# Per-channel squeeze-expand MLP with folded batch norms and sigmoid gate

A Trainium2 kernel in raw Bass, and a series of changes to it. Each change is traced through the code, then its result is given.

The kernel takes the 512 batch rows in two halves of two 128-row tiles and, for each of 64 channels, multiplies by W1, applies a folded norm and relu, multiplies by W2, applies a second folded norm and a sigmoid. The sync queue loads x pieces into `slots` and weight lots into four `raw` buffers; GpSimd multiplies the lots by the norm scales, the tensor engine transposes them, and the scalar engine copies them into `wt`. In the squeeze phase the tensor engine also transposes x, four matmul banks rotate, and the vector engine accumulates four 128-wide chunks in `h`. In the expand phase the vector engine adds the shifts held in `spread`, writes the result over `slots`, and the scalar engine applies the sigmoid and stores. Counting semaphores order the engines, with many of the awaited values computed by `products`, `turns`, `items`, `lots` or `spreads`.

## The reference

~~~python
import numpy as np
import jax
import jax.numpy as jnp
def _softmax(x, axis=-1):
    return jax.nn.softmax(x, axis=axis)
def _gelu(x):
    return jax.nn.gelu(x, approximate=True)
def _silu(x):
    return jax.nn.silu(x)
def _sigmoid(x):
    return jax.nn.sigmoid(x)
def _layernorm(x, axis=-1, eps=1e-05):
    m = jnp.mean(x, axis=axis, keepdims=True)
    v = jnp.var(x, axis=axis, keepdims=True)
    return (x - m) / jnp.sqrt(v + eps)
def _scatter_add(tgt, idx, src, axis=0):
    return tgt.at[idx].add(src)
def _segment_sum(src, seg, n):
    return jax.ops.segment_sum(src, seg, n)
kernel_name = 'mk_rec_standalone_d1_rec_r8_756f7b'
def setup_inputs(seed: int=0):
    np.random.seed(seed)
    _w = jnp.asarray
    def _rec_inputs():
        import jax
        import jax.numpy as jnp
        _rk = jax.random.key(seed)
        r_x = -7.10856e-05 + 0.999911 * jax.random.normal(jax.random.fold_in(_rk, 1), (512, 512, 64), jnp.float32)
        return r_x
    r_x = _rec_inputs()
    def _L0_rec_setup():
        import jax, jax.numpy as jnp
        import numpy as np
        B, DIM, C = (256, 512, 64)
        INTER = DIM // 4
        EPS = 1e-05
        key = jax.random.key(seed)
        ks = jax.random.split(key, 14)
        def n(k, shape, scale=0.05):
            return jax.random.normal(k, shape, dtype=jnp.float32) * scale
        return {'x': jax.random.normal(ks[0], (B, DIM, C), dtype=jnp.float32), 'W1': n(ks[1], (C, INTER, DIM)), 'b1': n(ks[2], (C, INTER)), 'g1': 1.0 + n(ks[3], (C, INTER)), 'be1': n(ks[4], (C, INTER)), 'm1': n(ks[5], (C, INTER)), 'v1': jax.random.uniform(ks[6], (C, INTER), dtype=jnp.float32, minval=0.5, maxval=1.5), 'W2': n(ks[7], (C, DIM, INTER)), 'b2': n(ks[8], (C, DIM)), 'g2': 1.0 + n(ks[9], (C, DIM)), 'be2': n(ks[10], (C, DIM)), 'm2': n(ks[11], (C, DIM)), 'v2': jax.random.uniform(ks[12], (C, DIM), dtype=jnp.float32, minval=0.5, maxval=1.5)}
    _L0_rec_all = _L0_rec_setup()
    _L0_rec_in = {k: v for k, v in _L0_rec_all.items() if k in ('W1', 'b1', 'g1', 'be1', 'm1', 'v1', 'W2', 'b2', 'g2', 'be2', 'm2', 'v2')}
    del _L0_rec_all
    return {'r_x': r_x, 'L0_rec_W1': _L0_rec_in['W1'], 'L0_rec_b1': _L0_rec_in['b1'], 'L0_rec_g1': _L0_rec_in['g1'], 'L0_rec_be1': _L0_rec_in['be1'], 'L0_rec_m1': _L0_rec_in['m1'], 'L0_rec_v1': _L0_rec_in['v1'], 'L0_rec_W2': _L0_rec_in['W2'], 'L0_rec_b2': _L0_rec_in['b2'], 'L0_rec_g2': _L0_rec_in['g2'], 'L0_rec_be2': _L0_rec_in['be2'], 'L0_rec_m2': _L0_rec_in['m2'], 'L0_rec_v2': _L0_rec_in['v2']}
def reference(r_x, L0_rec_W1, L0_rec_b1, L0_rec_g1, L0_rec_be1, L0_rec_m1, L0_rec_v1, L0_rec_W2, L0_rec_b2, L0_rec_g2, L0_rec_be2, L0_rec_m2, L0_rec_v2):
    import jax
    import jax.numpy as jnp
    def _L0_rec_ref(x, W1, b1, g1, be1, m1, v1, W2, b2, g2, be2, m2, v2):
        import jax, jax.numpy as jnp
        import numpy as np
        B, DIM, C = (256, 512, 64)
        INTER = DIM // 4
        EPS = 1e-05
        h = jnp.einsum('bdc,cid->bci', x, W1) + b1[None]
        h = (h - m1[None]) * (g1[None] * jax.lax.rsqrt(v1 + EPS)[None]) + be1[None]
        h = jax.nn.relu(h)
        y = jnp.einsum('bci,cdi->bcd', h, W2) + b2[None]
        y = (y - m2[None]) * (g2[None] * jax.lax.rsqrt(v2 + EPS)[None]) + be2[None]
        w = jax.nn.sigmoid(jnp.transpose(y, (0, 2, 1)))
        return w
    y = _L0_rec_ref(r_x, L0_rec_W1, L0_rec_b1, L0_rec_g1, L0_rec_be1, L0_rec_m1, L0_rec_v1, L0_rec_W2, L0_rec_b2, L0_rec_g2, L0_rec_be2, L0_rec_m2, L0_rec_v2)
    return y
_drawn_inputs = setup_inputs
def setup_inputs(seed=0):
    import zlib
    import numpy as np
    out = dict(_drawn_inputs(seed))
    spreads = {}
    factors = {'L0_rec_b1': 5.659,
     'L0_rec_g1': 4.965,
     'L0_rec_be1': 5.899,
     'L0_rec_m1': 5.697,
     'L0_rec_g2': 200.0,
     'L0_rec_be2': 24.268,
     'L0_rec_v2': 21.836}
    for name, (base, spread) in spreads.items():
        noise = np.random.default_rng([zlib.crc32(name.encode()), seed]).standard_normal(out[name].shape)
        drawn = base * np.exp(spread * noise) if base else spread * noise
        out[name] = jnp.asarray(drawn.astype(out[name].dtype))
    for name, factor in factors.items():
        out[name] = (out[name] * factor).astype(out[name].dtype)
    return out
~~~

## The kernel

This version passes the check below.

~~~python
import concourse.bass as bass
from concourse import mybir
from contextlib import ExitStack
def squeeze_expand_gate_kernel(nc, x, W1, b1, g1, be1, m1, v1, W2, b2, g2, be2, m2, v2, out):
    fp32, bf16 = mybir.dt.float32, mybir.dt.bfloat16
    ALU = mybir.AluOpType
    ACT = mybir.ActivationFunctionType
    P = nc.NUM_PARTITIONS
    EPS = 1e-5
    B, D, C = x.shape
    I = W1.shape[1]
    assert I == P and D % P == 0
    HALVES = 2
    TILES = B // (HALVES * P)
    CHUNKS = D // P
    BANK = 512
    GC = BANK // P
    GROUPS = C // GC
    LAST_T, LAST_J, LAST_G = TILES - 1, CHUNKS - 1, GROUPS - 1
    assert TILES == 2
    LOT = 2
    LOTS = GROUPS // LOT
    RAW = 4
    PIECES = 4
    LEAD = (LOT, RAW * LOT)
    PAIRS = C // 2
    PARTS = 3
    MM_BANKS = 4
    N_PHASE = CHUNKS * TILES * GROUPS
    N_ITEMS = CHUNKS * GROUPS
    with ExitStack() as ctx:
        def sb(name, shape, dt=fp32):
            return ctx.enter_context(nc.sbuf_tensor(name, shape, dt))
        def sem(name):
            return ctx.enter_context(nc.semaphore(name))
        h = sb("h", [P, C, TILES * P])
        wt = sb("wt", [P, C * P])
        wt_c = wt[:, :].rearrange("p (c n) -> p c n", c=C)
        spread = sb("spread", [P, C * P])
        shifts = spread[:, :].rearrange("p (g d c) -> p g d c", g=GROUPS, c=GC)
        slots = [sb(f"slot{t}", [P, P, C]) for t in range(TILES)]
        turned = [sb(f"turned{s}", [P, GC, P]) for s in range(2)]
        raw = [sb(f"raw{s}", [P, LOT * GC, P]) for s in range(RAW)]
        ident = sb("ident", [P, P])
        ones_at = sb("ones_at", [PARTS * PAIRS, PAIRS], bf16)
        s1t = sb("s1t", [P, C])
        t1t = sb("t1t", [P, C])
        s2t = sb("s2t", [P, CHUNKS, PAIRS, 2])
        t2p = sb("t2p", [PARTS * PAIRS, 2, D], bf16)
        R1, R2 = C, PARTS * PAIRS
        E2 = 2 * D
        tmp1 = h[:, C - 4:C, :].rearrange("p c b -> p (c b)")
        assert 7 * I <= 4 * TILES * P and 7 * E2 + E2 // 2 <= C * P
        prm1 = [tmp1[0:R1, k * I:(k + 1) * I] for k in range(7)]
        prm2 = [spread[0:R2, k * E2:(k + 1) * E2] for k in range(7)]
        part_bf = spread[0:R2, 7 * E2:7 * E2 + E2 // 2].bitcast(bf16)
        scale1, shift1, scale2 = prm1[1], prm1[0], prm2[1]
        psum = [ctx.enter_context(nc.psum_tensor(f"bank{k}", [P, BANK], fp32)) for k in range(8)]
        mm_bank = psum[0:MM_BANKS]
        turn_bank = psum[4:6]
        prep_bank1, spread_bank1 = [psum[6]], [psum[7]]
        prep_bank2, spread_bank2 = [psum[6], psum[4]], [psum[7], psum[5]]
        prep_bank0 = [psum[6], psum[7]]
        ident_made = sem("ident_made")
        params_loaded = [sem(f"params{k}_loaded") for k in (1, 2)]
        dve_step = sem("dve_step")
        root_asked = sem("root_asked")
        root_done = sem("root_done")
        bn1_worked = sem("bn1_worked")
        bn2_worked = sem("bn2_worked")
        bn_turned = sem("bn_turned")
        bn1_ready = sem("bn1_ready")
        bn2_ready = sem("bn2_ready")
        x_loaded = [sem(f"x_loaded{t}") for t in range(TILES)]
        raw_loaded = [sem(f"raw_loaded{s}") for s in range(RAW)]
        raw_scaled = sem("raw_scaled")
        turn_made = sem("turn_made")
        turn_copied = sem("turn_copied")
        prep_made = sem("prep_made")
        prep_copied = sem("prep_copied")
        spread_made = sem("spread_made")
        spread_copied = sem("spread_copied")
        group_made = sem("group_made")
        group_taken = sem("group_taken")
        relu_done = sem("relu_done")
        sigm_done = sem("sigm_done")
        stored = [[sem(f"stored{t}_{p}") for p in range(PIECES)] for t in range(TILES)]
        def products(half, phase, j, t, g):
            return (TILES * GROUPS) * j + (N_PHASE * (2 * half + phase) + t * GROUPS + g + 1)
        def turns(half, j, t, g):
            return (TILES * GROUPS) * j + (N_PHASE * half + t * GROUPS + g + 1)
        def items(half, phase, j, g):
            return GROUPS * j + (N_ITEMS * (2 * half + phase) + g + 1)
        def lots(half, phase, j, q):
            return LOTS * j + (N_ITEMS // LOT * (2 * half + phase) + q + 1)
        def spreads(half, j, g):
            return GROUPS * j + (N_ITEMS * half + g + 1)
        layer1, layer2 = (b1, g1, be1, m1, v1), (b2, g2, be2, m2, v2)
        block = ctx.enter_context(nc.Block())
        @block.sync
        def _(sp):
            def load_x(half, j, t, p):
                n = P // PIECES
                row = (half * TILES + t) * P
                sp.dma_start(slots[t][:, p * n:(p + 1) * n, :],
                             x[row:row + P, bass.ds(j * P + p * n, n), :]).then_inc(x_loaded[t], 16)
            def load_lot(half, phase, j, q):
                if type(j) is int and lots(half, phase, j, q) > RAW or type(j) is not int:
                    sp.wait_ge(prep_made, items(half, phase, j, LOT * (q - RAW) + LOT - 1))
                c = slice(q * LOT * GC, (q + 1) * LOT * GC)
                src = (W1[c, :, bass.ts(j, P)].rearrange("c i d -> i c d") if phase == 0 else
                       W2[c, bass.ts(j, P), :].rearrange("c d i -> d c i"))
                sp.dma_start(raw[q % RAW][:, :, :], src).then_inc(raw_loaded[q % RAW], 16)
            load_x(0, 0, 0, 0)
            for k in range(3, 5):
                sp.dma_start(prm1[k], layer1[k]).then_inc(params_loaded[0], 16)
            load_lot(0, 0, 0, 0)
            for p in range(1, PIECES):
                load_x(0, 0, 0, p)
            for q in range(1, LOTS - 2):
                load_lot(0, 0, 0, q)
            for p in range(PIECES):
                if p >= PIECES - 2:
                    load_lot(0, 0, 0, LOTS - PIECES + p)
                load_x(0, 0, LAST_T, p)
            for k in range(5):
                pairs = layer2[k].rearrange("(c two) d -> c (two d)", two=2)
                for part in range(PARTS):
                    sp.dma_start(prm2[k][part * PAIRS:(part + 1) * PAIRS], pairs).then_inc(params_loaded[1], 16)
            for half in range(HALVES):
                with sp.Fori(0, LAST_J) as j:
                    for q in range(RAW):
                        load_lot(half, 0, j + 1, q)
                    sp.wait_ge(turn_made, turns(half, j, 0, LAST_G))
                    for p in range(PIECES):
                        load_x(half, j + 1, 0, p)
                        load_lot(half, 0, j + 1, RAW + p)
                    sp.wait_ge(turn_made, turns(half, j, LAST_T, LAST_G))
                    for p in range(PIECES):
                        load_x(half, j + 1, LAST_T, p)
                with sp.Fori(0, CHUNKS) as k:
                    for q in range(LOTS):
                        load_lot(half, 1, k, q)
                if half < HALVES - 1:
                    for t in range(TILES):
                        for q in range(t * RAW, (t + 1) * RAW):
                            load_lot(half + 1, 0, 0, q)
                        for p in range(PIECES):
                            sp.wait_ge(stored[t][p], 16 * CHUNKS * (half + 1))
                            load_x(half + 1, 0, t, p)
        @block.gpsimd
        def _(pool):
            nc.gpsimd.memset(ident[:, :], 0.0).then_inc(ident_made, 1)
            pool.wait_ge(ident_made, 1)
            nc.gpsimd.affine_select(out=ident[:, :], in_=ident[:, :], compare_op=ALU.not_equal, fill=1.0,
                                    base=0, pattern=[[-1, P]], channel_multiplier=1).then_inc(ident_made, 1)
            def scale_lot(half, phase, j, q, scales):
                use = (LOTS // RAW) * (CHUNKS * (2 * half + phase)) + q // RAW + 1
                pool.wait_ge(raw_loaded[q % RAW], (16 * LOTS // RAW) * j + 16 * use)
                r = raw[q % RAW][:, :, :]
                nc.gpsimd.tensor_tensor(r, r, scales.unsqueeze(2).to_broadcast([P, LOT * GC, P]),
                                        ALU.mult).then_inc(raw_scaled, 1)
            pool.wait_ge(bn1_ready, 1)
            for half in range(HALVES):
                with pool.Fori(0, CHUNKS) as j:
                    for q in range(LOTS):
                        scale_lot(half, 0, j, q, s1t[:, q * LOT * GC:(q + 1) * LOT * GC])
                if half == 0:
                    pool.wait_ge(bn2_ready, 1)
                for k in range(CHUNKS):
                    for q in range(LOTS):
                        scale_lot(half, 1, k, q, s2t[:, k, :, :].rearrange("p c two -> p (c two)")
                                  [:, q * LOT * GC:(q + 1) * LOT * GC])
        @block.tensor
        def _(pe):
            def turn(half, j, t, g):
                if g == 0:
                    tiles = 16 * PIECES * (CHUNKS * half + 1)
                    pe.wait_ge(x_loaded[t], (16 * PIECES) * j + tiles)
                for c in range(GC):
                    tr = nc.tensor.transpose(turn_bank[g % 2][:, c * P:(c + 1) * P],
                                             slots[t][:, :, g * GC + c], ident[:, :])
                tr.then_inc(turn_made, 1)
            def prep(half, phase, j, g, banks):
                if g % LOT == 0:
                    pe.wait_ge(raw_scaled, lots(half, phase, j, g // LOT))
                if type(j) is not int or items(half, phase, j, g) > len(banks):
                    pe.wait_ge(prep_copied, items(half, phase, j, g - len(banks)))
                for c in range(GC):
                    tr = nc.tensor.transpose(banks[g % len(banks)][:, c * P:(c + 1) * P],
                                             raw[g // LOT % RAW][:, g % LOT * GC + c, :], ident[:, :])
                tr.then_inc(prep_made, 1)
            def spread_shifts(half, k, g, banks):
                if type(k) is not int or spreads(half, k, g) > len(banks):
                    pe.wait_ge(spread_copied, spreads(half, k, g - len(banks)))
                for n in range(GC // 2):
                    pair = g * GC // 2 + n
                    mm = nc.tensor.matmul(banks[g % len(banks)][:, n * 2 * P:(n + 1) * 2 * P],
                                          ones_at[:, pair:pair + 1].to_broadcast([R2, P]),
                                          t2p[:, :, bass.ts(k, P)], start=True, stop=True)
                mm.then_inc(spread_made, 1)
            def squeeze_tile(half, j, t, turn_next, between):
                for g in range(GROUPS):
                    if g < LAST_G:
                        turn(half, j, t, g + 1)
                    else:
                        turn_next()
                    pe.wait_ge(turn_copied, turns(half, j, t, g))
                    if t == 0:
                        pe.wait_ge(prep_copied, items(half, 0, j, g))
                    pe.wait_ge(group_taken, products(half, 0, j, t, g))
                    for c in range(GC):
                        mm = nc.tensor.matmul(mm_bank[g % MM_BANKS][:, c * P:(c + 1) * P],
                                              wt_c[:, g * GC + c, :], turned[g % 2][:, c, :],
                                              start=True, stop=True)
                    mm.then_inc(group_made, 1)
                    between(g)
            def expand_tile(half, k, t, between):
                pe.wait_ge(relu_done, GROUPS // 2 * (TILES * half + t + 1))
                for g in range(GROUPS):
                    if t == 0:
                        pe.wait_ge(prep_copied, items(half, 1, k, g))
                    pe.wait_ge(group_taken, products(half, 1, k, t, g))
                    for c in range(GC):
                        mm = nc.tensor.matmul(mm_bank[g % MM_BANKS][:, c * P:(c + 1) * P],
                                              h[:, g * GC + c, t * P:(t + 1) * P], wt_c[:, g * GC + c, :],
                                              start=True, stop=True)
                    mm.then_inc(group_made, 1)
                    between(g)
            def nothing(g=0):
                pass
            pe.wait_ge(ident_made, 2)
            pe.wait_ge(bn1_worked, 1)
            nc.tensor.transpose(mm_bank[0][:, 0:C], scale1, ident[0:R1, 0:R1])
            nc.tensor.transpose(mm_bank[0][:, C:2 * C], shift1, ident[0:R1, 0:R1]).then_inc(bn_turned, 1)
            for g in range(LEAD[0]):
                prep(0, 0, 0, g, prep_bank0)
            for half in range(HALVES):
                def squeeze_chunk(j, rest_of_first):
                    squeeze_tile(half, j, 0, lambda: turn(half, j, LAST_T, 0), rest_of_first)
                    squeeze_tile(half, j, LAST_T, lambda: turn(half, j + 1, 0, 0),
                                 lambda g: prep(half, 0, j + 1, g, prep_bank1))
                def rest_of_first(g):
                    if g + LEAD[half] < GROUPS:
                        prep(half, 0, 0, g + LEAD[half], prep_bank0)
                pe.wait_ge(prep_copied, items(half, 0, 0, LEAD[half] - 1))
                if half > 0:
                    pe.wait_ge(spread_copied, spreads(half - 1, LAST_J, LAST_G))
                turn(half, 0, 0, 0)
                squeeze_chunk(0, rest_of_first)
                with pe.Fori(1, LAST_J) as j:
                    squeeze_chunk(j, nothing)
                if half == 0:
                    pe.wait_ge(bn2_worked, 1)
                    pe.wait_ge(group_taken, products(0, 0, LAST_J, 0, MM_BANKS - 1))
                    for k in range(CHUNKS):
                        for two in range(2):
                            n = 2 * k + two
                            tr = nc.tensor.transpose(mm_bank[MM_BANKS - 1][:, n * PAIRS:(n + 1) * PAIRS],
                                                     scale2[0:PAIRS, two * D + k * P:two * D + (k + 1) * P],
                                                     ident[0:PAIRS, 0:PAIRS])
                    tr.then_inc(bn_turned, 1)
                    pe.wait_ge(bn2_ready, 1)
                squeeze_tile(half, LAST_J, 0, lambda: turn(half, LAST_J, LAST_T, 0), nothing)
                def first_of_phase2(g):
                    prep(half, 1, 0, g, prep_bank1)
                    spread_shifts(half, 0, g, spread_bank1)
                squeeze_tile(half, LAST_J, LAST_T, nothing, first_of_phase2)
                pe.wait_ge(prep_copied, items(half, 1, 0, LAST_G))
                pe.wait_ge(spread_copied, spreads(half, 0, LAST_G))
                with pe.Fori(0, LAST_J) as k:
                    expand_tile(half, k, 0, nothing)
                    def next_of_phase2(g):
                        prep(half, 1, k + 1, g, prep_bank2)
                        spread_shifts(half, k + 1, g, spread_bank2)
                    expand_tile(half, k, LAST_T, next_of_phase2)
                expand_tile(half, LAST_J, 0, nothing)
                def first_of_next_half(g):
                    if half < HALVES - 1 and g < LEAD[half + 1]:
                        prep(half + 1, 0, 0, g, prep_bank2)
                expand_tile(half, LAST_J, LAST_T, first_of_next_half)
        @block.scalar
        def _(act):
            for k in range(3):
                act.dma_start(prm1[k], layer1[k]).then_inc(params_loaded[0], 16)
            def root(layer, y):
                act.wait_ge(root_asked, layer)
                nc.scalar.activation(y, y, ACT.Sqrt).then_inc(root_done, 1)
            root(1, prm1[5])
            def copy_turned(half, j, t, g):
                act.wait_ge(turn_made, turns(half, j, t, g))
                nc.scalar.activation(turned[g % 2][:, :, :].rearrange("p c b -> p (c b)"),
                                     turn_bank[g % 2][:, :], ACT.Copy).then_inc(turn_copied, 1)
            def copy_prep(half, phase, j, g, banks):
                act.wait_ge(prep_made, items(half, phase, j, g))
                nc.scalar.activation(wt[:, g * BANK:(g + 1) * BANK], banks[g % len(banks)][:, :],
                                     ACT.Copy).then_inc(prep_copied, 1)
            def relu(half, t, g):
                act.wait_ge(group_taken, products(half, 0, LAST_J, t, g) + MM_BANKS)
                part = h[:, (g - 1) * GC:(g + 1) * GC, t * P:(t + 1) * P]
                nc.scalar.activation(part, part, ACT.Relu).then_inc(relu_done, 1)
            def sigmoid(half, k, t, g):
                act.wait_ge(group_taken, products(half, 1, k, t, g) + MM_BANKS)
                part = slots[t][:, :, (g - 1) * GC:(g + 1) * GC]
                nc.scalar.activation(part, part, ACT.Sigmoid).then_inc(sigm_done, 1)
            def turned_tile(half, j, t, turned_next, between):
                for g in range(GROUPS):
                    if g < LAST_G:
                        copy_turned(half, j, t, g + 1)
                    else:
                        turned_next()
                    between(g)
            def output_tile(half, k, t, between):
                for g in range(GROUPS):
                    between(g)
                    if g % 2 == 1 and g > 2:
                        sigmoid(half, k, t, g - 2)
                sigmoid(half, k, t, LAST_G)
                act.wait_ge(sigm_done, (GROUPS // 2 * TILES) * k + GROUPS // 2 * (TILES * CHUNKS * half + t + 1))
            def store(half, k, t, p):
                n = P // PIECES
                row = (half * TILES + t) * P
                act.dma_start(out[row:row + P, bass.ds(k * P + p * n, n), :],
                              slots[t][:, p * n:(p + 1) * n, :]).then_inc(stored[t][p], 16)
            def output_chunk(half, k, between, paced):
                output_tile(half, k, 0, nothing)
                for p in range(1 if paced else PIECES):
                    store(half, k, 0, p)
                def between_and_store(g):
                    between(g)
                    if paced and g % 3 == 2 and g // 3 + 1 < PIECES:
                        store(half, k, 0, g // 3 + 1)
                output_tile(half, k, LAST_T, between_and_store)
                for p in range(PIECES):
                    store(half, k, LAST_T, p)
            def nothing(g=0):
                pass
            for g in range(LEAD[0]):
                copy_prep(0, 0, 0, g, prep_bank0)
            for half in range(HALVES):
                def turned_chunk(j, rest_of_first, with_root2=False):
                    turned_tile(half, j, 0, lambda: copy_turned(half, j, LAST_T, 0), rest_of_first)
                    def next_of_phase1(g):
                        act.wait_ge(group_made, products(half, 0, j, LAST_T, g))
                        copy_prep(half, 0, j + 1, g, prep_bank1)
                        if with_root2 and g == 5:
                            root(2, prm2[5])
                    turned_tile(half, j, LAST_T, lambda: copy_turned(half, j + 1, 0, 0), next_of_phase1)
                def rest_of_first(g):
                    if g + LEAD[half] < GROUPS:
                        copy_prep(half, 0, 0, g + LEAD[half], prep_bank0)
                copy_turned(half, 0, 0, 0)
                turned_chunk(0, rest_of_first, with_root2=half == 0)
                with act.Fori(1, LAST_J) as j:
                    turned_chunk(j, nothing)
                def relus(t, g):
                    if g % 2 == 1 and g > 2:
                        relu(half, t, g - 2)
                    if g == LAST_G:
                        relu(half, t, g)
                def first_of_phase2(g):
                    act.wait_ge(group_made, products(half, 0, LAST_J, LAST_T, g))
                    copy_prep(half, 1, 0, g, prep_bank1)
                    relus(LAST_T, g)
                turned_tile(half, LAST_J, 0, lambda: copy_turned(half, LAST_J, LAST_T, 0), lambda g: relus(0, g))
                turned_tile(half, LAST_J, LAST_T, nothing, first_of_phase2)
                def next_of_phase2(g):
                    act.wait_ge(group_made, products(half, 1, k, LAST_T, g))
                    copy_prep(half, 1, k + 1, g, prep_bank2)
                def first_of_next_half(g):
                    if half < HALVES - 1 and g < LEAD[half + 1]:
                        act.wait_ge(group_made, products(half, 1, LAST_J, LAST_T, g))
                        copy_prep(half + 1, 0, 0, g, prep_bank2)
                with act.Fori(0, LAST_J) as k:
                    output_chunk(half, k, next_of_phase2, paced=True)
                output_chunk(half, LAST_J, first_of_next_half, paced=False)
            for t in range(TILES):
                for p in range(PIECES):
                    act.wait_ge(stored[t][p], 16 * CHUNKS * HALVES)
        @block.vector
        def _(dve):
            steps = [0]
            def step(instruction):
                steps[0] += 1
                instruction.then_inc(dve_step, 1)
                dve.wait_ge(dve_step, steps[0])
            def add_group(half, j, t, g, base):
                dve.wait_ge(group_made, products(half, 0, j, t, g))
                nc.vector.tensor_tensor(h[:, g * GC:(g + 1) * GC, t * P:(t + 1) * P],
                                        mm_bank[g % MM_BANKS][:, :].rearrange("p (c b) -> p c b", c=GC),
                                        base, ALU.add).then_inc(group_taken, 1)
            def so_far(t, g):
                return h[:, g * GC:(g + 1) * GC, t * P:(t + 1) * P]
            def shift1_of(g):
                return t1t[:, g * GC:(g + 1) * GC].unsqueeze(2).to_broadcast([P, GC, P])
            def copy_shifts(half, k, g, banks):
                dve.wait_ge(spread_made, spreads(half, k, g))
                nc.vector.tensor_copy(shifts[:, g, :, :],
                                      banks[g % len(banks)][:, :].rearrange("p (c d) -> p d c", c=GC)
                                      ).then_inc(spread_copied, 1)
            def output_tile(half, k, t, spread_next):
                if type(k) is int and k == 0:
                    dve.wait_ge(turn_made, turns(half, LAST_J, t, LAST_G))
                else:
                    for p in range(PIECES):
                        dve.wait_ge(stored[t][p], 16 * k + 16 * CHUNKS * half)
                for g in range(GROUPS):
                    if t == 0:
                        dve.wait_ge(spread_copied, spreads(half, k, g))
                    dve.wait_ge(group_made, products(half, 1, k, t, g))
                    nc.vector.tensor_tensor(slots[t][:, :, g * GC:(g + 1) * GC],
                                            mm_bank[g % MM_BANKS][:, :].rearrange("p (c d) -> p d c", c=GC),
                                            shifts[:, g, :, :], ALU.add).then_inc(group_taken, 1)
                    if spread_next and g > 0:
                        dve.wait_ge(group_taken, products(half, 1, k, t, g - 1) + MM_BANKS)
                        copy_shifts(half, k + 1, g - 1, spread_bank2)
                if spread_next:
                    dve.wait_ge(group_taken, products(half, 1, k, t, LAST_G) + MM_BANKS)
                    copy_shifts(half, k + 1, LAST_G, spread_bank2)
            b, g_, be, m, v, y, w = prm1
            dve.wait_ge(params_loaded[0], 16 * 5)
            step(nc.vector.tensor_scalar(v, v, EPS, None, ALU.add))
            nc.vector.reciprocal(y, v).then_inc(root_asked, 1)
            dve.wait_ge(root_done, 1)
            step(nc.vector.tensor_tensor(w, y, y, ALU.mult))
            step(nc.vector.tensor_tensor(w, w, v, ALU.mult))
            step(nc.vector.tensor_scalar(w, w, -0.5, 1.5, ALU.mult, ALU.add))
            step(nc.vector.tensor_tensor(y, y, w, ALU.mult))
            step(nc.vector.tensor_tensor(g_, g_, y, ALU.mult))
            step(nc.vector.tensor_tensor(b, b, m, ALU.subtract))
            step(nc.vector.tensor_tensor(b, b, g_, ALU.mult))
            nc.vector.tensor_tensor(b, b, be, ALU.add).then_inc(bn1_worked, 1)
            dve.wait_ge(bn_turned, 1)
            nc.vector.tensor_copy(s1t[:, :], mm_bank[0][:, 0:C]).then_inc(bn1_ready, 1)
            nc.vector.tensor_copy(t1t[:, :], mm_bank[0][:, C:2 * C]).then_inc(bn1_ready, 1)
            dve.wait_ge(bn1_ready, 2)
            dve.sem_inc(group_taken, MM_BANKS)
            def layer2_step(n):
                b, g_, be, m, v, y, w = prm2
                quarter = E2 // 4
                if n == 0:
                    dve.wait_ge(params_loaded[1], 16 * 5 * PARTS)
                    step(nc.vector.tensor_scalar(v, v, EPS, None, ALU.add))
                if n < 4:
                    inv = nc.vector.reciprocal(y[:, n * quarter:(n + 1) * quarter], v[:, n * quarter:(n + 1) * quarter])
                    if n == 3:
                        inv.then_inc(root_asked, 1)
                elif n == 4:
                    dve.wait_ge(root_done, 2)
                    step(nc.vector.tensor_tensor(w, y, y, ALU.mult))
                elif n == 5:
                    step(nc.vector.tensor_tensor(w, w, v, ALU.mult))
                elif n == 6:
                    step(nc.vector.tensor_scalar(w, w, -0.5, 1.5, ALU.mult, ALU.add))
                elif n == 7:
                    step(nc.vector.tensor_tensor(y, y, w, ALU.mult))
                elif n == 8:
                    step(nc.vector.tensor_tensor(g_, g_, y, ALU.mult))
                elif n == 9:
                    step(nc.vector.tensor_tensor(b, b, m, ALU.subtract))
                elif n == 10:
                    step(nc.vector.tensor_tensor(b, b, g_, ALU.mult))
                elif n == 11:
                    step(nc.vector.tensor_tensor(b, b, be, ALU.add))
                elif n - 12 < PARTS:
                    rows = slice((n - 12) * PAIRS, (n - 11) * PAIRS)
                    step(nc.vector.tensor_copy(part_bf, b))
                    step(nc.vector.tensor_copy(t2p[rows].rearrange("p two d -> p (two d)"), part_bf[rows]))
                    step(nc.vector.tensor_tensor(b, b, part_bf, ALU.subtract))
                else:
                    dve.wait_ge(ident_made, 2)
                    for part in range(PARTS):
                        rows = slice(part * PAIRS, (part + 1) * PAIRS)
                        last = nc.vector.tensor_copy(ones_at[rows], ident[rows, rows])
                    last.then_inc(bn2_worked, 1)
            assert GROUPS >= 13 + PARTS
            for half in range(HALVES):
                for t in range(TILES):
                    for g in range(GROUPS):
                        add_group(half, 0, t, g, shift1_of(g))
                        if half == 0 and t == LAST_T:
                            layer2_step(g)
                with dve.Fori(1, LAST_J) as j:
                    for t in range(TILES):
                        for g in range(GROUPS):
                            add_group(half, j, t, g, so_far(t, g))
                if half == 0:
                    dve.wait_ge(bn_turned, 2)
                    nc.vector.tensor_copy(s2t[:, :, :, :].rearrange("p k c two -> p k two c"),
                                          mm_bank[MM_BANKS - 1][:, 0:CHUNKS * C].rearrange(
                                              "p (k two c) -> p k two c", k=CHUNKS, two=2)
                                          ).then_inc(bn2_ready, 1)
                else:
                    dve.wait_ge(group_taken, products(half - 1, 1, LAST_J, LAST_T, LAST_G) + MM_BANKS)
                for t in range(TILES):
                    for g in range(GROUPS):
                        add_group(half, LAST_J, t, g, so_far(t, g))
                        if t == LAST_T:
                            copy_shifts(half, 0, g, spread_bank1)
                for t in range(TILES):
                    output_tile(half, 0, t, t == LAST_T)
                with dve.Fori(1, LAST_J) as k:
                    for t in range(TILES):
                        output_tile(half, k, t, t == LAST_T)
                for t in range(TILES):
                    output_tile(half, LAST_J, t, False)
_INS = ["r_x", "L0_rec_W1", "L0_rec_b1", "L0_rec_g1", "L0_rec_be1", "L0_rec_m1", "L0_rec_v1",
        "L0_rec_W2", "L0_rec_b2", "L0_rec_g2", "L0_rec_be2", "L0_rec_m2", "L0_rec_v2"]
def kernel(**inputs):
    import numpy as _np
    import concourse.bacc as _bacc
    from concourse import mybir as _mybir
    from concourse.bass_utils import run_bass_kernel_spmd as _run
    nc = _bacc.Bacc("TRN2", target_bir_lowering=False, num_devices=1, dynamic_dma_scratch_size=1024)
    arrays, args = {}, []
    for name in _INS:
        a = _np.ascontiguousarray(inputs[name])
        arrays[name] = a
        args.append(nc.dram_tensor(name, a.shape, _mybir.dt.from_np(a.dtype), kind="ExternalInput").ap())
    shape = inputs["r_x"].shape
    args.append(nc.dram_tensor("out", shape, _mybir.dt.float32, kind="ExternalOutput").ap())
    squeeze_expand_gate_kernel(nc, *args)
    return _run(nc, [arrays], core_ids=[0]).results[0]["out"]
~~~

## The check

Each version is built for the chip and then run in the instruction-level simulator with its race detector on. The run must end, and the outputs must be finite and agree with the reference within bounds. A version can fail by a data race (a PSUM bank conflict among them), a semaphore race, a deadlock, NaN or inf, wrong values, a read of memory that it has not written, or a refusal by the build. The simulator fills memory that was never written with NaN and refuses most reads of bytes that still belong to an earlier tile.

## Change 1, to the kernel above

~~~diff
--- before.py
+++ after.py
@@ -22,7 +22,8 @@
     LOTS = GROUPS // LOT
     RAW = 4
     PIECES = 4
-    LEAD = (LOT, RAW * LOT)
+    STORES = 4
+    LEAD = (2 * LOT, RAW * LOT)
     PAIRS = C // 2
     PARTS = 3
     MM_BANKS = 4
@@ -84,7 +85,7 @@
         group_taken = sem("group_taken")
         relu_done = sem("relu_done")
         sigm_done = sem("sigm_done")
-        stored = [[sem(f"stored{t}_{p}") for p in range(PIECES)] for t in range(TILES)]
+        stored = [sem(f"stored{t}") for t in range(TILES)]
         def products(half, phase, j, t, g):
             return (TILES * GROUPS) * j + (N_PHASE * (2 * half + phase) + t * GROUPS + g + 1)
         def turns(half, j, t, g):
@@ -95,7 +96,6 @@
             return LOTS * j + (N_ITEMS // LOT * (2 * half + phase) + q + 1)
         def spreads(half, j, g):
             return GROUPS * j + (N_ITEMS * half + g + 1)
-        layer1, layer2 = (b1, g1, be1, m1, v1), (b2, g2, be2, m2, v2)
         block = ctx.enter_context(nc.Block())
         @block.sync
         def _(sp):
@@ -111,22 +111,16 @@
                 src = (W1[c, :, bass.ts(j, P)].rearrange("c i d -> i c d") if phase == 0 else
                        W2[c, bass.ts(j, P), :].rearrange("c d i -> d c i"))
                 sp.dma_start(raw[q % RAW][:, :, :], src).then_inc(raw_loaded[q % RAW], 16)
-            load_x(0, 0, 0, 0)
-            for k in range(3, 5):
-                sp.dma_start(prm1[k], layer1[k]).then_inc(params_loaded[0], 16)
-            load_lot(0, 0, 0, 0)
-            for p in range(1, PIECES):
+            for q in range(2):
+                load_lot(0, 0, 0, q)
+            for p in range(PIECES):
                 load_x(0, 0, 0, p)
-            for q in range(1, LOTS - 2):
+            for q in range(2, LOTS - 2):
                 load_lot(0, 0, 0, q)
             for p in range(PIECES):
                 if p >= PIECES - 2:
                     load_lot(0, 0, 0, LOTS - PIECES + p)
                 load_x(0, 0, LAST_T, p)
-            for k in range(5):
-                pairs = layer2[k].rearrange("(c two) d -> c (two d)", two=2)
-                for part in range(PARTS):
-                    sp.dma_start(prm2[k][part * PAIRS:(part + 1) * PAIRS], pairs).then_inc(params_loaded[1], 16)
             for half in range(HALVES):
                 with sp.Fori(0, LAST_J) as j:
                     for q in range(RAW):
@@ -145,8 +139,8 @@
                     for t in range(TILES):
                         for q in range(t * RAW, (t + 1) * RAW):
                             load_lot(half + 1, 0, 0, q)
+                        sp.wait_ge(stored[t], 16 * STORES * CHUNKS * (half + 1))
                         for p in range(PIECES):
-                            sp.wait_ge(stored[t][p], 16 * CHUNKS * (half + 1))
                             load_x(half + 1, 0, t, p)
         @block.gpsimd
         def _(pool):
@@ -281,8 +275,12 @@
                 expand_tile(half, LAST_J, LAST_T, first_of_next_half)
         @block.scalar
         def _(act):
-            for k in range(3):
-                act.dma_start(prm1[k], layer1[k]).then_inc(params_loaded[0], 16)
+            for k, p in enumerate((b1, g1, be1, m1, v1)):
+                act.dma_start(prm1[k], p).then_inc(params_loaded[0], 16)
+            for k, p in enumerate((b2, g2, be2, m2, v2)):
+                for part in range(PARTS):
+                    act.dma_start(prm2[k][part * PAIRS:(part + 1) * PAIRS],
+                                  p.rearrange("(c two) d -> c (two d)", two=2)).then_inc(params_loaded[1], 16)
             def root(layer, y):
                 act.wait_ge(root_asked, layer)
                 nc.scalar.activation(y, y, ACT.Sqrt).then_inc(root_done, 1)
@@ -318,13 +316,13 @@
                 sigmoid(half, k, t, LAST_G)
                 act.wait_ge(sigm_done, (GROUPS // 2 * TILES) * k + GROUPS // 2 * (TILES * CHUNKS * half + t + 1))
             def store(half, k, t, p):
-                n = P // PIECES
+                n = P // STORES
                 row = (half * TILES + t) * P
                 act.dma_start(out[row:row + P, bass.ds(k * P + p * n, n), :],
-                              slots[t][:, p * n:(p + 1) * n, :]).then_inc(stored[t][p], 16)
+                              slots[t][:, p * n:(p + 1) * n, :]).then_inc(stored[t], 16)
             def output_chunk(half, k, between, paced):
                 output_tile(half, k, 0, nothing)
-                for p in range(1 if paced else PIECES):
+                for p in range(1 if paced else STORES):
                     store(half, k, 0, p)
                 def between_and_store(g):
                     between(g)
@@ -375,8 +373,7 @@
                     output_chunk(half, k, next_of_phase2, paced=True)
                 output_chunk(half, LAST_J, first_of_next_half, paced=False)
             for t in range(TILES):
-                for p in range(PIECES):
-                    act.wait_ge(stored[t][p], 16 * CHUNKS * HALVES)
+                act.wait_ge(stored[t], 16 * STORES * CHUNKS * HALVES)
         @block.vector
         def _(dve):
             steps = [0]
@@ -402,8 +399,7 @@
                 if type(k) is int and k == 0:
                     dve.wait_ge(turn_made, turns(half, LAST_J, t, LAST_G))
                 else:
-                    for p in range(PIECES):
-                        dve.wait_ge(stored[t][p], 16 * k + 16 * CHUNKS * half)
+                    dve.wait_ge(stored[t], (16 * STORES) * k + 16 * STORES * CHUNKS * half)
                 for g in range(GROUPS):
                     if t == 0:
                         dve.wait_ge(spread_copied, spreads(half, k, g))
~~~

The change merges the per-piece `stored` semaphores into one per tile, issues all parameter loads from the scalar queue, reorders the first `load_x` and `load_lot` calls, and sets `LEAD[0]` to four. Two things are to be checked: whether each awaited total on `stored[t]` is reachable only once every store it covers has landed, and whether `prep`, `copy_prep` and `load_lot` never wait on one another in a cycle.

Each chunk issues four `store` calls per tile, each adding 16 to `stored[t]`: 64 per chunk, 256 per half. From chunk 1 on, the vector engine awaits `(16 * STORES) * k + 16 * STORES * CHUNKS * half` before writing chunk k into `slots[t]`. The stores of chunk k follow that tile's sigmoids, which follow those writes through `group_taken`. While it waits, only the counted stores can have been issued, so the total needs all of them. The sync queue awaits 256 after the first half, and second-half stores depend on the `load_x` behind that wait.

All twenty parameter loads stand ahead of the scalar queue's first wait. Lots 0 to 3 carry no wait. Lots 4 and 5 await `prep_made` of 2 and 4, which the four leading `prep` calls give from lots 0 and 1, with four matching `copy_prep` calls emptying the two banks. Lots 6 and 7 await 6 and 8, which `rest_of_first` gives from lots 2 and 3 and tile 0, all queued earlier. No circle closes.

Verdict: it passes the check.

Result: the version passed the check.

## Change 2, to the kernel above

~~~diff
--- before.py
+++ after.py
@@ -36,9 +36,9 @@
         h = sb("h", [P, C, TILES * P])
         wt = sb("wt", [P, C * P])
         wt_c = wt[:, :].rearrange("p (c n) -> p c n", c=C)
-        spread = sb("spread", [P, C * P])
-        shifts = spread[:, :].rearrange("p (g d c) -> p g d c", g=GROUPS, c=GC)
-        slots = [sb(f"slot{t}", [P, P, C]) for t in range(TILES)]
+        spread = sb("spread", [P, P * C])
+        shifts = spread[:, :].rearrange("p (d c) -> p d c", c=C)
+        slots = [sb(f"slot{s}", [P, P, C]) for s in range(TILES)]
         turned = [sb(f"turned{s}", [P, GC, P]) for s in range(2)]
         raw = [sb(f"raw{s}", [P, LOT * GC, P]) for s in range(RAW)]
         ident = sb("ident", [P, P])
@@ -85,6 +85,12 @@
         relu_done = sem("relu_done")
         sigm_done = sem("sigm_done")
         stored = [[sem(f"stored{t}_{p}") for p in range(PIECES)] for t in range(TILES)]
+        def x_tile(half, t):
+            return slots[(t + half) % TILES]
+        def out_tile(half, k, t):
+            return shifts if type(k) is int and k == LAST_J and t == LAST_T else x_tile(half, t)
+        def stores(half, k, t):
+            return 16 * k + 16 * ((CHUNKS if t < LAST_T else LAST_J) * half + 1)
         def products(half, phase, j, t, g):
             return (TILES * GROUPS) * j + (N_PHASE * (2 * half + phase) + t * GROUPS + g + 1)
         def turns(half, j, t, g):
@@ -102,7 +108,7 @@
             def load_x(half, j, t, p):
                 n = P // PIECES
                 row = (half * TILES + t) * P
-                sp.dma_start(slots[t][:, p * n:(p + 1) * n, :],
+                sp.dma_start(x_tile(half, t)[:, p * n:(p + 1) * n, :],
                              x[row:row + P, bass.ds(j * P + p * n, n), :]).then_inc(x_loaded[t], 16)
             def load_lot(half, phase, j, q):
                 if type(j) is int and lots(half, phase, j, q) > RAW or type(j) is not int:
@@ -145,8 +151,9 @@
                     for t in range(TILES):
                         for q in range(t * RAW, (t + 1) * RAW):
                             load_lot(half + 1, 0, 0, q)
+                        before = CHUNKS * half + (LAST_J if t == 0 else CHUNKS)
                         for p in range(PIECES):
-                            sp.wait_ge(stored[t][p], 16 * CHUNKS * (half + 1))
+                            sp.wait_ge(stored[LAST_T - t][p], 16 * before)
                             load_x(half + 1, 0, t, p)
         @block.gpsimd
         def _(pool):
@@ -179,7 +186,7 @@
                     pe.wait_ge(x_loaded[t], (16 * PIECES) * j + tiles)
                 for c in range(GC):
                     tr = nc.tensor.transpose(turn_bank[g % 2][:, c * P:(c + 1) * P],
-                                             slots[t][:, :, g * GC + c], ident[:, :])
+                                             x_tile(half, t)[:, :, g * GC + c], ident[:, :])
                 tr.then_inc(turn_made, 1)
             def prep(half, phase, j, g, banks):
                 if g % LOT == 0:
@@ -301,7 +308,7 @@
                 nc.scalar.activation(part, part, ACT.Relu).then_inc(relu_done, 1)
             def sigmoid(half, k, t, g):
                 act.wait_ge(group_taken, products(half, 1, k, t, g) + MM_BANKS)
-                part = slots[t][:, :, (g - 1) * GC:(g + 1) * GC]
+                part = out_tile(half, k, t)[:, :, (g - 1) * GC:(g + 1) * GC]
                 nc.scalar.activation(part, part, ACT.Sigmoid).then_inc(sigm_done, 1)
             def turned_tile(half, j, t, turned_next, between):
                 for g in range(GROUPS):
@@ -321,7 +328,7 @@
                 n = P // PIECES
                 row = (half * TILES + t) * P
                 act.dma_start(out[row:row + P, bass.ds(k * P + p * n, n), :],
-                              slots[t][:, p * n:(p + 1) * n, :]).then_inc(stored[t][p], 16)
+                              out_tile(half, k, t)[:, p * n:(p + 1) * n, :]).then_inc(stored[t][p], 16)
             def output_chunk(half, k, between, paced):
                 output_tile(half, k, 0, nothing)
                 for p in range(1 if paced else PIECES):
@@ -395,12 +402,14 @@
                 return t1t[:, g * GC:(g + 1) * GC].unsqueeze(2).to_broadcast([P, GC, P])
             def copy_shifts(half, k, g, banks):
                 dve.wait_ge(spread_made, spreads(half, k, g))
-                nc.vector.tensor_copy(shifts[:, g, :, :],
+                nc.vector.tensor_copy(shifts[:, :, g * GC:(g + 1) * GC],
                                       banks[g % len(banks)][:, :].rearrange("p (c d) -> p d c", c=GC)
                                       ).then_inc(spread_copied, 1)
             def output_tile(half, k, t, spread_next):
                 if type(k) is int and k == 0:
                     dve.wait_ge(turn_made, turns(half, LAST_J, t, LAST_G))
+                elif type(k) is int and k == LAST_J and t == LAST_T:
+                    dve.wait_ge(group_taken, products(half, 1, k, 0, LAST_G) + MM_BANKS)
                 else:
                     for p in range(PIECES):
                         dve.wait_ge(stored[t][p], 16 * k + 16 * CHUNKS * half)
@@ -408,9 +417,9 @@
                     if t == 0:
                         dve.wait_ge(spread_copied, spreads(half, k, g))
                     dve.wait_ge(group_made, products(half, 1, k, t, g))
-                    nc.vector.tensor_tensor(slots[t][:, :, g * GC:(g + 1) * GC],
+                    nc.vector.tensor_tensor(out_tile(half, k, t)[:, :, g * GC:(g + 1) * GC],
                                             mm_bank[g % MM_BANKS][:, :].rearrange("p (c d) -> p d c", c=GC),
-                                            shifts[:, g, :, :], ALU.add).then_inc(group_taken, 1)
+                                            shifts[:, :, g * GC:(g + 1) * GC], ALU.add).then_inc(group_taken, 1)
                     if spread_next and g > 0:
                         dve.wait_ge(group_taken, products(half, 1, k, t, g - 1) + MM_BANKS)
                         copy_shifts(half, k + 1, g - 1, spread_bank2)
@@ -491,7 +500,8 @@
                                               "p (k two c) -> p k two c", k=CHUNKS, two=2)
                                           ).then_inc(bn2_ready, 1)
                 else:
-                    dve.wait_ge(group_taken, products(half - 1, 1, LAST_J, LAST_T, LAST_G) + MM_BANKS)
+                    for p in range(PIECES):
+                        dve.wait_ge(stored[LAST_T][p], 16 * CHUNKS * half)
                 for t in range(TILES):
                     for g in range(GROUPS):
                         add_group(half, LAST_J, t, g, so_far(t, g))
~~~

The change swaps the `slots` between halves, relays `shifts`, and builds each half's last output tile in `shifts`. Two things are to be checked: whether `stored[LAST_T - t][p]` reaching `16 * before` proves that the stores from the slot `load_x` refills have landed, whatever other stores increment that semaphore, and whether `copy_shifts` in the second half writes `spread` only after the stores reading it have finished.

In the first half `x_tile(0, 1)` is `slots[1]`, and for t = 0 the second half's `load_x` refills `x_tile(1, 0)`, again `slots[1]`. There `before` is 3, so the sync queue awaits 48 on `stored[1][p]`, meant as the stores of chunks 0 to 2. The store of chunk 3 reads `shifts`, yet it too ends in `.then_inc(stored[t][p], 16)` on that semaphore.

Before that last tile the vector engine awaits `group_taken`, not `stored`, and the store needs nothing queued behind the sync wait. Third and fourth store can therefore be in flight together. The Trainium skill's page "DMA: Bandwidth & Descriptors" says the up to 16 engines of a DMA finish independently, and a later DMA's increments can fill an earlier one's count.

For `copy_shifts`, 64 needs all four first-half stores, and the next increment lies behind that wait, so this place holds. But 48 may mix the third and fourth stores' increments, so `load_x` can overwrite rows of `slots[1]` still being stored.

Verdict: it fails with a semaphore race.

Result: the version failed with a semaphore race.

~~~text
SemaphoreRace: Activation (I-6170) increments semaphore 132:stored1_0 from 48 to 64 and is not ordered after SP (I-300)'s wait for it >= 48, which can be met by Activation (I-6090) (incremented it to 48) and also by this update: on hardware the wait may pass after either.
~~~

## Change 3, to the kernel above

~~~diff
--- before.py
+++ after.py
@@ -22,7 +22,8 @@
     LOTS = GROUPS // LOT
     RAW = 4
     PIECES = 4
-    LEAD = (LOT, RAW * LOT)
+    STORES = 4
+    LEAD = (2 * LOT, RAW * LOT)
     PAIRS = C // 2
     PARTS = 3
     MM_BANKS = 4
~~~

The change raises the first entry of `LEAD` from two groups to four and adds a constant `STORES`. Two things are to be checked: whether `prep` and `copy_prep` take the same groups in the same order through `prep_bank0`, each bank being copied before reuse, and whether the first four `prep` calls need no lot whose `load_lot` waits on later tensor work.

With `LEAD[0]` at 4, the tensor engine's opening loop runs `prep` for groups 0 to 3 and the scalar engine's runs `copy_prep` for the same four. Then both `rest_of_first` functions take group `g + LEAD[half]`, groups 4 to 15 for g from 0 to 11. Both use `prep_bank0`, two banks chosen by `g % len(banks)`. From group 2 on, `prep` awaits `prep_copied` of g - 1, the count reached once group g - 2 has left that bank. Squeeze group g still awaits `prep_copied` of g + 1 before it reads `wt`, and the order of groups is the same on both sides.

The four leading `prep` calls need lots 0 and 1 only, and lots 0 to 3 are loaded without a wait. Lots 4 and 5 await `prep_made` of 2 and 4, both reached in the opening loop. Lots 6 and 7 await 6 and 8, made after squeeze groups 0 to 3 from lots 2 and 3. Those groups need x tile 0, whose four pieces are queued ahead of lot 1. Each of these waits rests on loads queued earlier.

Verdict: it passes the check.

Result: the version passed the check.
